# A change to a kernel

A Trainium2 kernel in Tile for eight cores. Each change is traced through the code before it is run; then its result is given, and at the end why.

## The inputs

From the reference program:

~~~python
kernel_name = 'mk_adj_resnorm_d4_adj_r2_aa1e63'
~~~

The reference program's inputs, by name, type and shape, before any split over the cores:

~~~text
x: bfloat16 [2048, 256]
adj: bfloat16 [2048, 2048]
L0_gnn_W: bfloat16 [8, 256, 32]
L0_gnn_b: bfloat16 [8, 32]
L1_gnn_W: bfloat16 [256, 1024]
L1_gnn_a: bfloat16 [4, 512, 1]
L2_gnn_W1: bfloat16 [512, 256]
L2_gnn_b1: bfloat16 [256]
L2_gnn_W2: bfloat16 [512, 256]
L2_gnn_b2: bfloat16 [256]
L3_gnn_W: bfloat16 [256, 256]
~~~

## The kernel

This version passes the check below.

~~~python
import concourse.bass as bass
from concourse import mybir
from concourse.masks import make_identity
BF = mybir.dt.bfloat16
F32 = mybir.dt.float32
ACTF = mybir.ActivationFunctionType
ALU = mybir.AluOpType
AX = mybir.AxisListType
def input_shard_spec():
    return {"adj": (("core_a", "core_b", "hbm"), None)}
def kernel(tc, ins, outs):
    nc = tc.nc
    out = outs[0]
    groups = [list(range(8))]
    x, adj = ins["x"], ins["adj"]
    W0, b0 = ins["L0_gnn_W"], ins["L0_gnn_b"]
    W1, a1 = ins["L1_gnn_W"], ins["L1_gnn_a"]
    W2a, b2a, W2b, b2b = ins["L2_gnn_W1"], ins["L2_gnn_b1"], ins["L2_gnn_W2"], ins["L2_gnn_b2"]
    W3 = ins["L3_gnn_W"]
    with tc.sbuf_pool(name="sb", bufs=1) as sb, tc.sbuf_pool(name="wk", bufs=2) as wk, \
            tc.psum_pool(name="ps", bufs=1) as ps:
        def bank_a(shape, dt=F32):
            return ps.tile(shape, dt, name="pa", tag="a", bufs=4)
        def bank_t(shape, dt=BF):
            return ps.tile(shape, dt, name="pt", tag="t", bufs=2)
        def bank_y():
            return ps.tile([128, 256], F32, name="py", tag="y", bufs=2)
        adj_sb = sb.tile([128, 2, 2048], BF, name="adj_sb")
        x_all = sb.tile([128, 8, 2, 256], BF, name="x_all")
        x_own = sb.tile([128, 2, 256], BF, name="x_own")
        adjv = adj[:, :].rearrange("(p b) j -> p b j", b=2)
        xv = x[:, :].rearrange("(r p f) d -> p r f d", r=8, p=128)
        for g in range(4):
            nc.sync.dma_start(out=adj_sb[:, :, g * 512:(g + 1) * 512], in_=adjv[:, :, g * 512:(g + 1) * 512])
            nc.scalar.dma_start(out=x_all[:, 2 * g:2 * g + 2], in_=xv[:, 2 * g:2 * g + 2])
        W0_sb = sb.tile([128, 2, 8, 32], BF, name="W0_sb")
        for kc in range(2):
            nc.sync.dma_start(out=W0_sb[:, kc], in_=W0[:, kc * 128:(kc + 1) * 128, :].rearrange("h k e -> k h e"))
        pid = nc.sync.partition_id()
        nc.sync.dma_start(out=x_own[:], in_=x[bass.ds(pid * 256, 256), :].rearrange("(p f) d -> p f d", f=2))
        W1_sb = sb.tile([128, 2, 1024], BF, name="W1_sb")
        nc.scalar.dma_start(out=W1_sb[:], in_=W1[:, :].rearrange("(c k) n -> k c n", k=128))
        a16 = sb.tile([16, 128], BF, name="a16")
        nc.sync.dma_start(out=a16[:], in_=a1[:, :, :].flatten().rearrange("(q d) -> q d", d=128))
        bias = sb.tile([1, 3, 256], BF, name="bias")
        for n, bsrc in enumerate((b0[:, :].flatten(), b2a[:], b2b[:])):
            nc.sync.dma_start(out=bias[:, n], in_=bsrc.unsqueeze(0))
        W2a_sb = sb.tile([128, 4, 256], BF, name="W2a_sb")
        W2b_sb = sb.tile([128, 4, 256], BF, name="W2b_sb")
        W3_sb = sb.tile([128, 2, 256], BF, name="W3_sb")
        nc.scalar.dma_start(out=W2a_sb[:], in_=W2a[:, :].rearrange("(c k) n -> k c n", k=128))
        nc.scalar.dma_start(out=W2b_sb[:], in_=W2b[:, :].rearrange("(c k) n -> k c n", k=128))
        nc.scalar.dma_start(out=W3_sb[:], in_=W3[:, :].rearrange("(c k) n -> k c n", k=128))
        ident = sb.tile([128, 128], BF, name="ident")
        make_identity(nc, ident[:])
        identp = sb.tile([128, 2, 256], BF, name="identp")
        nc.vector.memset(identp[:], 0.0)
        for b in range(2):
            nc.vector.tensor_copy(identp[:, b, b * 128:(b + 1) * 128], ident[:])
        ident4 = sb.tile([4, 4], F32, name="ident4")
        nc.vector.tensor_copy(ident4[:], ident[0:4, 0:4])
        ones = sb.tile([128, 128], BF, name="ones")
        nc.vector.memset(ones[:], 1.0)
        eps = sb.tile([128, 1], F32, name="eps")
        nc.vector.memset(eps[:], 1e-5)
        e1_own = sb.tile([128, 2, 258], BF, name="e1_own")
        nc.vector.memset(e1_own[:, :, 256:258], 4.0)
        e2_own = sb.tile([128, 2, 256], BF, name="e2_own")
        e3_own = sb.tile([128, 2, 256], BF, name="e3_own")
        e4_own = sb.tile([128, 2, 256], BF, name="e4_own")
        o_own = sb.tile([128, 2, 256], BF, name="o_own")
        d_own = sb.tile([4, 2, 128], F32, name="d_own")
        E1 = [sb.tile([128, 8, 258], BF, name=f"E1_{b}") for b in range(2)]
        E2 = [sb.tile([128, 8, 256], BF, name=f"E2_{b}") for b in range(2)]
        E3 = [sb.tile([128, 8, 256], BF, name=f"E3_{b}") for b in range(2)]
        E4 = [sb.tile([128, 8, 256], BF, name=f"E4_{b}") for b in range(2)]
        EO = [sb.tile([128, 8, 256], BF, name=f"EO_{b}") for b in range(2)]
        D = sb.tile([4, 8, 256], F32, name="D")
        adjT = sb.tile([128, 16, 2, 128], BF, name="adjT")
        def exchange(pairs):
            with tc.collective(replica_groups=groups, shared_outs=[o[:] for o, _ in pairs], sems=len(pairs)) as cc:
                for sem, (o, i) in zip(cc.sems, pairs):
                    inc = cc.remote_dma_broadcast_einops(o[:], i, remote_sem=sem, repeat="R p f -> S p R f")
                    cc.wait_inc(sem, inc, acquire=[o[:]])
        def aggregate(src, extra=None):
            res = wk.tile([128, 2, 256], BF, name="aggT")
            accs = [bank_a([128, 256]) for _ in range(2)]
            if extra is not None:
                for b in range(2):
                    for dc in range(2):
                        nc.tensor.matmul(accs[dc][:], lhsT=extra[:, b, dc * 128:(dc + 1) * 128], rhs=identp[:, b],
                                         start=(b == 0), stop=False)
            order = [(b, r) for b in range(2) for r in range(8)]
            for n, (b, r) in enumerate(order):
                for dc in range(2):
                    nc.tensor.matmul(accs[dc][:], lhsT=src(r, b)[:, dc * 128:(dc + 1) * 128],
                                     rhs=adjT[:, 2 * r + b].rearrange("p a i -> p (a i)"),
                                     start=(n == 0 and extra is None), stop=(n == 15))
            for dc in range(2):
                if dc == 0:
                    nc.scalar.copy(res[:, dc], accs[dc][:])
                else:
                    nc.vector.tensor_copy(res[:, dc], accs[dc][:])
            return res
        def ln_stats(src, extra_scale=None):
            st = wk.tile([128, 6], F32, name="st", bufs=4)
            mv = wk.tile([128, 2], F32, name="mv", bufs=4)
            lv = wk.tile([128, 1], F32, name="lv", bufs=4)
            rs = wk.tile([128, 1], F32, name="rs", bufs=4)
            nc.vector.bn_stats(st[:], src)
            nc.vector.bn_aggr(mv[:], st[:])
            nc.scalar.activation(lv[:], mv[:, 1:2], ACTF.Ln, bias=eps[:])
            nc.scalar.activation(rs[:], lv[:], ACTF.Exp, scale=-0.5)
            return mv, rs
        def ln_apply(dst, src, mv, rs):
            nc.vector.tensor_scalar(dst, src, mv[:, 0:1], rs[:], ALU.subtract, ALU.mult)
        def transposed(src, name):
            dst = sb.tile([128, 2, 256], BF, name=name)
            pt = bank_t([128, 2, 256])
            for b in range(2):
                for dc in range(2):
                    nc.tensor.transpose(pt[:, dc, b * 128:(b + 1) * 128], src[:, b, dc * 128:(dc + 1) * 128], ident[:])
            nc.vector.tensor_copy(dst[:], pt[:])
            return dst
        for g in range(4):
            pt = bank_t([128, 4, 2, 128])
            for c in range(4):
                cc_ = 4 * g + c
                r, f = cc_ // 2, cc_ % 2
                for b in range(2):
                    nc.tensor.transpose(pt[:, c, b], adj_sb[:, b, r * 256 + f:r * 256 + 256:2], ident[:])
            if g % 2 == 0:
                nc.vector.tensor_copy(adjT[:, 4 * g:4 * g + 4], pt[:])
            else:
                nc.scalar.copy(adjT[:, 4 * g:4 * g + 4], pt[:])
        aggT = aggregate(lambda r, b: x_all[:, r, b])
        for b in range(2):
            y = bank_y()
            nc.tensor.matmul(y[:], lhsT=ident[:], rhs=x_own[:, b], start=True, stop=False)
            nc.tensor.matmul(y[:], lhsT=ones[0:1, :], rhs=bias[:, 0], start=False, stop=False)
            for dc in range(2):
                nc.tensor.matmul(y[:], lhsT=aggT[:, dc, b * 128:(b + 1) * 128],
                                 rhs=W0_sb[:, dc].rearrange("p h e -> p (h e)"), start=False, stop=(dc == 1))
            mv, rs = ln_stats(y[:])
            ln_apply(e1_own[:, b, 0:256], y[:], mv, rs)
        pt = bank_t([128, 16])
        nc.tensor.transpose(pt[:], a16[:], ident[0:16, 0:16])
        aT = sb.tile([128, 16], BF, name="aT")
        nc.vector.tensor_copy(aT[:], pt[:])
        W1T = sb.tile([128, 2, 8, 128], BF, name="W1T")
        for kc in range(2):
            pt = bank_t([128, 8, 128])
            for q in range(8):
                nc.tensor.transpose(pt[:, q], W1_sb[:, kc, q * 128:(q + 1) * 128], ident[:])
            nc.vector.tensor_copy(W1T[:, kc], pt[:])
        pw = bank_a([128, 2, 4, 2])
        for kc in range(2):
            for h in range(4):
                for dc in range(2):
                    nc.tensor.matmul(pw[:, kc, h], lhsT=W1T[:, kc, 2 * h + dc],
                                     rhs=aT[:, 4 * h + dc:4 * h + 4:2], start=(dc == 0), stop=(dc == 1))
        WaD = sb.tile([128, 2, 4], BF, name="WaD")
        WaS = sb.tile([128, 2, 4, 128], BF, name="WaS")
        nc.vector.tensor_copy(WaD[:], pw[:, :, :, 1])
        nc.vector.tensor_copy(WaS[:].rearrange("p c h m -> p (c h) m"),
                              pw[:, :, :, 0].rearrange("p c h -> p (c h)").unsqueeze(2).to_broadcast([128, 8, 128]))
        x1T = transposed(e1_own, "x1T")
        pd = bank_a([4, 256])
        for dc in range(2):
            nc.tensor.matmul(pd[:], lhsT=WaD[:, dc], rhs=x1T[:, dc], start=(dc == 0), stop=(dc == 1))
        nc.vector.tensor_copy(d_own[:].rearrange("h b i -> h (b i)"), pd[:])
        exchange([(E1[0], e1_own[:, 0]), (E1[1], e1_own[:, 1]),
                  (D, d_own[:].rearrange("h b i -> h (b i)"))])
        r_bc = sb.tile([128, 4, 256], BF, name="r_bc")
        for hp in range(2):
            pss = bank_a([128, 2, 256])
            for hh in range(2):
                for dc in range(2):
                    nc.tensor.matmul(pss[:, hh], lhsT=WaS[:, dc, 2 * hp + hh], rhs=x1T[:, dc],
                                     start=(dc == 0), stop=(dc == 1))
            nc.scalar.activation(r_bc[:, 2 * hp:2 * hp + 2], pss[:], ACTF.Exp, scale=0.99)
        eaT = sb.tile([128, 16, 256], BF, name="eaT")
        for g in range(4):
            nc.scalar.activation(eaT[:, 4 * g:4 * g + 4], adjT[:, 4 * g:4 * g + 4].rearrange("p c a i -> p c (a i)"), ACTF.Exp)
        dg = bank_a([128, 2])
        for b in range(2):
            for c in range(16):
                nc.tensor.matmul(dg[:, b:b + 1], lhsT=adjT[:, c, b], rhs=ones[:, 0:1], start=(c == 0), stop=(c == 15))
        dinv = sb.tile([128, 2], F32, name="dinv")
        one1 = sb.tile([128, 1], F32, name="one1")
        nc.vector.memset(one1[:], 1.0)
        nc.scalar.activation(dinv[:], dg[:], ACTF.Ln, bias=one1[:])
        nc.scalar.activation(dinv[:], dinv[:], ACTF.Exp, scale=-0.5)
        pdt = bank_t([128, 16, 4], F32)
        for c in range(16):
            r, b = c // 2, c % 2
            nc.tensor.transpose(pdt[:, c], D[:, r, b * 128:(b + 1) * 128], ident4[:])
        v = sb.tile([128, 16, 4], F32, name="v")
        vp = sb.tile([128, 16, 4], F32, name="vp")
        nc.scalar.activation(v[:], pdt[:], ACTF.Exp)
        nc.scalar.activation(vp[:], pdt[:], ACTF.Exp, scale=0.01)
        y1 = [bank_y() for _ in range(2)]
        for b in range(2):
            nc.tensor.matmul(y1[b][:], lhsT=ident[:], rhs=e1_own[:, b, 0:256], start=True, stop=False)
        corder = [2 * r + f for f in range(2) for r in range(8)]
        for h in range(4):
            po = [bank_a([128, 257]) for _ in range(2)]
            P = wk.tile([128, 16, 256], BF, name="P")
            for g in range(4):
                for n in range(4 * g, 4 * g + 4):
                    c = corder[n]
                    nc.vector.tensor_scalar(P[:, n], r_bc[:, h], v[:, c, h:h + 1], vp[:, c, h:h + 1], ALU.mult, ALU.max)
                f = g // 2
                r0 = (4 * g) % 8
                eav = eaT[:].rearrange("p (r f) i -> p f r i", f=2)[:, f, r0:r0 + 4]
                nc.vector.tensor_tensor(P[:, 4 * g:4 * g + 4], P[:, 4 * g:4 * g + 4], eav, ALU.mult)
                for n in range(4 * g, 4 * g + 4):
                    c = corder[n]
                    for b in range(2):
                        nc.tensor.matmul(po[b][:], lhsT=P[:, n, b * 128:(b + 1) * 128],
                                         rhs=E1[c % 2][:, c // 2, 0:257], start=(n == 0), stop=(n == 15))
            att = wk.tile([128, 2, 256], BF, name="att")
            attT = wk.tile([128, 2, 256], BF, name="attT")
            pt = bank_t([128, 2, 256])
            for b in range(2):
                rz = wk.tile([128, 1], F32, name="rz", bufs=4)
                nc.vector.reciprocal(rz[:], po[b][:, 256:257])
                nc.scalar.activation(att[:, b], po[b][:, 0:256], ACTF.Copy, scale=rz[:])
                for dc in range(2):
                    nc.tensor.transpose(pt[:, dc, b * 128:(b + 1) * 128], att[:, b, dc * 128:(dc + 1) * 128], ident[:])
            nc.scalar.copy(attT[:], pt[:])
            for b in range(2):
                for dc in range(2):
                    nc.tensor.matmul(y1[b][:], lhsT=attT[:, dc, b * 128:(b + 1) * 128],
                                     rhs=W1_sb[:, dc, h * 256:(h + 1) * 256],
                                     start=False, stop=(h == 3 and dc == 1))
        x2f = sb.tile([128, 2, 256], F32, name="x2f")
        for b in range(2):
            mv, rs = ln_stats(y1[b][:])
            ln_apply(e2_own[:, b], y1[b][:], mv, rs)
            nc.vector.tensor_copy(x2f[:, b], e2_own[:, b])
        exchange([(E2[0], e2_own[:, 0]), (E2[1], e2_own[:, 1])])
        x2T = transposed(e2_own, "x2T")
        aggT = aggregate(lambda r, b: E2[b][:, r])
        xh = sb.tile([128, 2, 256], F32, name="xh")
        for b in range(2):
            y = bank_y()
            nc.tensor.matmul(y[:], lhsT=ones[0:1, :], rhs=bias[:, 1], start=True, stop=False)
            for dc in range(2):
                nc.tensor.matmul(y[:], lhsT=x2T[:, dc, b * 128:(b + 1) * 128], rhs=W2a_sb[:, dc], start=False, stop=False)
            for dc in range(2):
                nc.tensor.matmul(y[:], lhsT=aggT[:, dc, b * 128:(b + 1) * 128], rhs=W2a_sb[:, 2 + dc], start=False, stop=(dc == 1))
            nc.scalar.activation(e3_own[:, b], y[:], ACTF.Relu)
            nc.vector.tensor_tensor(xh[:, b], e3_own[:, b], x2f[:, b], ALU.add)
        exchange([(E3[0], e3_own[:, 0]), (E3[1], e3_own[:, 1])])
        hT = transposed(e3_own, "hT")
        aggT = aggregate(lambda r, b: E3[b][:, r])
        x3f = sb.tile([128, 2, 256], F32, name="x3f")
        for b in range(2):
            y = bank_y()
            nc.tensor.matmul(y[:], lhsT=ones[0:1, :], rhs=bias[:, 2], start=True, stop=False)
            for dc in range(2):
                nc.tensor.matmul(y[:], lhsT=hT[:, dc, b * 128:(b + 1) * 128], rhs=W2b_sb[:, dc], start=False, stop=False)
            for dc in range(2):
                nc.tensor.matmul(y[:], lhsT=aggT[:, dc, b * 128:(b + 1) * 128], rhs=W2b_sb[:, 2 + dc], start=False, stop=(dc == 1))
            y3 = wk.tile([128, 256], F32, name="y3")
            nc.vector.scalar_tensor_tensor(y3[:], y[:], 0.0, xh[:, b], ALU.max, ALU.add)
            mv, rs = ln_stats(y3[:])
            rd = wk.tile([128, 1], F32, name="rd")
            nc.vector.tensor_tensor(rd[:], rs[:], dinv[:, b:b + 1], ALU.mult)
            ln_apply(e4_own[:, b], y3[:], mv, rd)
            ln_apply(x3f[:, b], y3[:], mv, rs)
        exchange([(E4[0], e4_own[:, 0]), (E4[1], e4_own[:, 1])])
        aggT = aggregate(lambda r, b: E4[b][:, r], extra=e4_own)
        for b in range(2):
            y = bank_y()
            for dc in range(2):
                nc.tensor.matmul(y[:], lhsT=aggT[:, dc, b * 128:(b + 1) * 128], rhs=W3_sb[:, dc], start=(dc == 0), stop=(dc == 1))
            z = wk.tile([128, 256], F32, name="z")
            nc.scalar.activation(z[:], y[:], ACTF.Relu, scale=dinv[:, b:b + 1])
            y4 = wk.tile([128, 256], F32, name="y4")
            nc.vector.tensor_tensor(y4[:], z[:], x3f[:, b], ALU.add)
            mv, rs = ln_stats(y4[:])
            ln_apply(o_own[:, b], y4[:], mv, rs)
        exchange([(EO[0], o_own[:, 0]), (EO[1], o_own[:, 1])])
        ov = out[:, :].rearrange("(r p f) d -> p r f d", r=8, p=128)
        for b in range(2):
            (nc.sync if b == 0 else nc.scalar).dma_start(out=ov[:, :, b], in_=EO[b][:])
~~~

## The check

Each version is built for the chip and then run in the instruction-level simulator with its race detector on. The run must end, and the outputs must be finite and agree with the reference within bounds. A version can fail by a data race, a semaphore race, a deadlock, NaN or inf, wrong values, a read of memory that it has not written, or a refusal by the build. The simulator fills memory that was never written with NaN and refuses most reads of bytes that still belong to an earlier tile. Tile gives a tile its slot at its first write; tiles of one tag take their slots in the order in which the code first writes them, while other ready work may be reordered; a deadlock over slots is found when the kernel is built.

## Change 1, to the kernel above

~~~diff
--- before.py
+++ after.py
@@ -5,7 +5,8 @@
 F32 = mybir.dt.float32
 ACTF = mybir.ActivationFunctionType
 ALU = mybir.AluOpType
-AX = mybir.AxisListType
+ENG = mybir.EngineType
+XW = 262
 def input_shard_spec():
     return {"adj": (("core_a", "core_b", "hbm"), None)}
 def kernel(tc, ins, outs):
@@ -18,91 +19,88 @@
     W2a, b2a, W2b, b2b = ins["L2_gnn_W1"], ins["L2_gnn_b1"], ins["L2_gnn_W2"], ins["L2_gnn_b2"]
     W3 = ins["L3_gnn_W"]
     with tc.sbuf_pool(name="sb", bufs=1) as sb, tc.sbuf_pool(name="wk", bufs=2) as wk, \
-            tc.psum_pool(name="ps", bufs=1) as ps:
+            tc.psum_pool(name="ps", bufs=1) as ps, \
+            tc.manual_schedule(engines={ENG.PE, ENG.DVE, ENG.Activation}):
         def bank_a(shape, dt=F32):
             return ps.tile(shape, dt, name="pa", tag="a", bufs=4)
         def bank_t(shape, dt=BF):
             return ps.tile(shape, dt, name="pt", tag="t", bufs=2)
         def bank_y():
             return ps.tile([128, 256], F32, name="py", tag="y", bufs=2)
+        a16 = sb.tile([16, 128], BF, name="a16")
+        W1_sb = sb.tile([128, 2, 1024], BF, name="W1_sb")
         adj_sb = sb.tile([128, 2, 2048], BF, name="adj_sb")
         x_all = sb.tile([128, 8, 2, 256], BF, name="x_all")
         x_own = sb.tile([128, 2, 256], BF, name="x_own")
+        W0_sb = sb.tile([128, 2, 8, 32], BF, name="W0_sb")
+        bias = sb.tile([1, 3, 256], BF, name="bias")
+        W2a_sb = sb.tile([128, 4, 256], BF, name="W2a_sb")
+        W2b_sb = sb.tile([128, 4, 256], BF, name="W2b_sb")
+        W3_sb = sb.tile([128, 2, 256], BF, name="W3_sb")
         adjv = adj[:, :].rearrange("(p b) j -> p b j", b=2)
         xv = x[:, :].rearrange("(r p f) d -> p r f d", r=8, p=128)
+        nc.sync.dma_start(out=a16[:], in_=a1[:, :, :].flatten().rearrange("(q d) -> q d", d=128))
+        for kc in range(2):
+            nc.sync.dma_start(out=W1_sb[:, kc], in_=W1[kc * 128:(kc + 1) * 128, :])
         for g in range(4):
             nc.sync.dma_start(out=adj_sb[:, :, g * 512:(g + 1) * 512], in_=adjv[:, :, g * 512:(g + 1) * 512])
-            nc.scalar.dma_start(out=x_all[:, 2 * g:2 * g + 2], in_=xv[:, 2 * g:2 * g + 2])
-        W0_sb = sb.tile([128, 2, 8, 32], BF, name="W0_sb")
+            nc.sync.dma_start(out=x_all[:, 2 * g:2 * g + 2], in_=xv[:, 2 * g:2 * g + 2])
         for kc in range(2):
             nc.sync.dma_start(out=W0_sb[:, kc], in_=W0[:, kc * 128:(kc + 1) * 128, :].rearrange("h k e -> k h e"))
         pid = nc.sync.partition_id()
         nc.sync.dma_start(out=x_own[:], in_=x[bass.ds(pid * 256, 256), :].rearrange("(p f) d -> p f d", f=2))
-        W1_sb = sb.tile([128, 2, 1024], BF, name="W1_sb")
-        nc.scalar.dma_start(out=W1_sb[:], in_=W1[:, :].rearrange("(c k) n -> k c n", k=128))
-        a16 = sb.tile([16, 128], BF, name="a16")
-        nc.sync.dma_start(out=a16[:], in_=a1[:, :, :].flatten().rearrange("(q d) -> q d", d=128))
-        bias = sb.tile([1, 3, 256], BF, name="bias")
         for n, bsrc in enumerate((b0[:, :].flatten(), b2a[:], b2b[:])):
             nc.sync.dma_start(out=bias[:, n], in_=bsrc.unsqueeze(0))
-        W2a_sb = sb.tile([128, 4, 256], BF, name="W2a_sb")
-        W2b_sb = sb.tile([128, 4, 256], BF, name="W2b_sb")
-        W3_sb = sb.tile([128, 2, 256], BF, name="W3_sb")
-        nc.scalar.dma_start(out=W2a_sb[:], in_=W2a[:, :].rearrange("(c k) n -> k c n", k=128))
-        nc.scalar.dma_start(out=W2b_sb[:], in_=W2b[:, :].rearrange("(c k) n -> k c n", k=128))
-        nc.scalar.dma_start(out=W3_sb[:], in_=W3[:, :].rearrange("(c k) n -> k c n", k=128))
+        nc.scalar.preload_act_table_set("natural_log_exp_and_others")
         ident = sb.tile([128, 128], BF, name="ident")
         make_identity(nc, ident[:])
-        identp = sb.tile([128, 2, 256], BF, name="identp")
-        nc.vector.memset(identp[:], 0.0)
-        for b in range(2):
-            nc.vector.tensor_copy(identp[:, b, b * 128:(b + 1) * 128], ident[:])
-        ident4 = sb.tile([4, 4], F32, name="ident4")
-        nc.vector.tensor_copy(ident4[:], ident[0:4, 0:4])
         ones = sb.tile([128, 128], BF, name="ones")
         nc.vector.memset(ones[:], 1.0)
         eps = sb.tile([128, 1], F32, name="eps")
         nc.vector.memset(eps[:], 1e-5)
-        e1_own = sb.tile([128, 2, 258], BF, name="e1_own")
-        nc.vector.memset(e1_own[:, :, 256:258], 4.0)
+        one1 = sb.tile([128, 1], F32, name="one1")
+        nc.vector.memset(one1[:], 1.0)
+        identp = sb.tile([128, 2, 256], BF, name="identp")
+        nc.gpsimd.memset(identp[:], 0.0)
+        for b in range(2):
+            nc.gpsimd.tensor_copy(identp[:, b, b * 128:(b + 1) * 128], ident[:])
+        X32 = sb.tile([128, 4, 2, XW // 2], F32, name="X")
+        X = X32[:].bitcast(BF)
+        nc.gpsimd.memset(X[:, :, :, 257:258], 0.0)
+        x1 = sb.tile([128, 2, 256], BF, name="x1")
         e2_own = sb.tile([128, 2, 256], BF, name="e2_own")
         e3_own = sb.tile([128, 2, 256], BF, name="e3_own")
         e4_own = sb.tile([128, 2, 256], BF, name="e4_own")
         o_own = sb.tile([128, 2, 256], BF, name="o_own")
-        d_own = sb.tile([4, 2, 128], F32, name="d_own")
-        E1 = [sb.tile([128, 8, 258], BF, name=f"E1_{b}") for b in range(2)]
+        EH32 = [[sb.tile([128, 8, XW // 2], F32, name=f"EH{h}_{b}") for b in range(2)] for h in range(4)]
+        EH = [[EH32[h][b][:].bitcast(BF) for b in range(2)] for h in range(4)]
         E2 = [sb.tile([128, 8, 256], BF, name=f"E2_{b}") for b in range(2)]
         E3 = [sb.tile([128, 8, 256], BF, name=f"E3_{b}") for b in range(2)]
         E4 = [sb.tile([128, 8, 256], BF, name=f"E4_{b}") for b in range(2)]
         EO = [sb.tile([128, 8, 256], BF, name=f"EO_{b}") for b in range(2)]
-        D = sb.tile([4, 8, 256], F32, name="D")
         adjT = sb.tile([128, 16, 2, 128], BF, name="adjT")
+        eaT = sb.tile([128, 2, 8, 256], BF, name="eaT")
+        def warm(n, width=256):
+            pt = bank_t([128, 512], F32)
+            for _ in range(n):
+                nc.tensor.matmul(pt[:, 0:width], lhsT=ident[:], rhs=identp[:].rearrange("p b i -> p (b i)")[:, 0:width],
+                                 start=True, stop=True)
         def exchange(pairs):
             with tc.collective(replica_groups=groups, shared_outs=[o[:] for o, _ in pairs], sems=len(pairs)) as cc:
                 for sem, (o, i) in zip(cc.sems, pairs):
                     inc = cc.remote_dma_broadcast_einops(o[:], i, remote_sem=sem, repeat="R p f -> S p R f")
                     cc.wait_inc(sem, inc, acquire=[o[:]])
-        def aggregate(src, extra=None):
+        def agg_mm(accs, src, n, c, extra):
+            for dc in range(2):
+                nc.tensor.matmul(accs[dc][:], lhsT=src[:, dc * 128:(dc + 1) * 128],
+                                 rhs=adjT[:, c].rearrange("p a i -> p (a i)"),
+                                 start=(n == 0 and not extra), stop=(n == 15))
+        def evac_agg(accs):
             res = wk.tile([128, 2, 256], BF, name="aggT")
-            accs = [bank_a([128, 256]) for _ in range(2)]
-            if extra is not None:
-                for b in range(2):
-                    for dc in range(2):
-                        nc.tensor.matmul(accs[dc][:], lhsT=extra[:, b, dc * 128:(dc + 1) * 128], rhs=identp[:, b],
-                                         start=(b == 0), stop=False)
-            order = [(b, r) for b in range(2) for r in range(8)]
-            for n, (b, r) in enumerate(order):
-                for dc in range(2):
-                    nc.tensor.matmul(accs[dc][:], lhsT=src(r, b)[:, dc * 128:(dc + 1) * 128],
-                                     rhs=adjT[:, 2 * r + b].rearrange("p a i -> p (a i)"),
-                                     start=(n == 0 and extra is None), stop=(n == 15))
-            for dc in range(2):
-                if dc == 0:
-                    nc.scalar.copy(res[:, dc], accs[dc][:])
-                else:
-                    nc.vector.tensor_copy(res[:, dc], accs[dc][:])
+            nc.scalar.copy(res[:, 0], accs[0][:])
+            nc.vector.tensor_copy(res[:, 1], accs[1][:])
             return res
-        def ln_stats(src, extra_scale=None):
+        def ln_stats(src):
             st = wk.tile([128, 6], F32, name="st", bufs=4)
             mv = wk.tile([128, 2], F32, name="mv", bufs=4)
             lv = wk.tile([128, 1], F32, name="lv", bufs=4)
@@ -114,35 +112,11 @@
             return mv, rs
         def ln_apply(dst, src, mv, rs):
             nc.vector.tensor_scalar(dst, src, mv[:, 0:1], rs[:], ALU.subtract, ALU.mult)
-        def transposed(src, name):
-            dst = sb.tile([128, 2, 256], BF, name=name)
-            pt = bank_t([128, 2, 256])
-            for b in range(2):
-                for dc in range(2):
-                    nc.tensor.transpose(pt[:, dc, b * 128:(b + 1) * 128], src[:, b, dc * 128:(dc + 1) * 128], ident[:])
-            nc.vector.tensor_copy(dst[:], pt[:])
-            return dst
-        for g in range(4):
-            pt = bank_t([128, 4, 2, 128])
-            for c in range(4):
-                cc_ = 4 * g + c
-                r, f = cc_ // 2, cc_ % 2
-                for b in range(2):
-                    nc.tensor.transpose(pt[:, c, b], adj_sb[:, b, r * 256 + f:r * 256 + 256:2], ident[:])
-            if g % 2 == 0:
-                nc.vector.tensor_copy(adjT[:, 4 * g:4 * g + 4], pt[:])
-            else:
-                nc.scalar.copy(adjT[:, 4 * g:4 * g + 4], pt[:])
-        aggT = aggregate(lambda r, b: x_all[:, r, b])
-        for b in range(2):
-            y = bank_y()
-            nc.tensor.matmul(y[:], lhsT=ident[:], rhs=x_own[:, b], start=True, stop=False)
-            nc.tensor.matmul(y[:], lhsT=ones[0:1, :], rhs=bias[:, 0], start=False, stop=False)
-            for dc in range(2):
-                nc.tensor.matmul(y[:], lhsT=aggT[:, dc, b * 128:(b + 1) * 128],
-                                 rhs=W0_sb[:, dc].rearrange("p h e -> p (h e)"), start=False, stop=(dc == 1))
-            mv, rs = ln_stats(y[:])
-            ln_apply(e1_own[:, b, 0:256], y[:], mv, rs)
+        def transpose_own(dst, src, b):
+            pt = bank_t([128, 2, 128])
+            for dc in range(2):
+                nc.tensor.transpose(pt[:, dc], src[:, b, dc * 128:(dc + 1) * 128], ident[:])
+            nc.vector.tensor_copy(dst[:, :, b * 128:(b + 1) * 128], pt[:])
         pt = bank_t([128, 16])
         nc.tensor.transpose(pt[:], a16[:], ident[0:16, 0:16])
         aT = sb.tile([128, 16], BF, name="aT")
@@ -159,130 +133,209 @@
                 for dc in range(2):
                     nc.tensor.matmul(pw[:, kc, h], lhsT=W1T[:, kc, 2 * h + dc],
                                      rhs=aT[:, 4 * h + dc:4 * h + 4:2], start=(dc == 0), stop=(dc == 1))
-        WaD = sb.tile([128, 2, 4], BF, name="WaD")
-        WaS = sb.tile([128, 2, 4, 128], BF, name="WaS")
-        nc.vector.tensor_copy(WaD[:], pw[:, :, :, 1])
-        nc.vector.tensor_copy(WaS[:].rearrange("p c h m -> p (c h) m"),
-                              pw[:, :, :, 0].rearrange("p c h -> p (c h)").unsqueeze(2).to_broadcast([128, 8, 128]))
-        x1T = transposed(e1_own, "x1T")
-        pd = bank_a([4, 256])
-        for dc in range(2):
-            nc.tensor.matmul(pd[:], lhsT=WaD[:, dc], rhs=x1T[:, dc], start=(dc == 0), stop=(dc == 1))
-        nc.vector.tensor_copy(d_own[:].rearrange("h b i -> h (b i)"), pd[:])
-        exchange([(E1[0], e1_own[:, 0]), (E1[1], e1_own[:, 1]),
-                  (D, d_own[:].rearrange("h b i -> h (b i)"))])
-        r_bc = sb.tile([128, 4, 256], BF, name="r_bc")
-        for hp in range(2):
-            pss = bank_a([128, 2, 256])
-            for hh in range(2):
-                for dc in range(2):
-                    nc.tensor.matmul(pss[:, hh], lhsT=WaS[:, dc, 2 * hp + hh], rhs=x1T[:, dc],
-                                     start=(dc == 0), stop=(dc == 1))
-            nc.scalar.activation(r_bc[:, 2 * hp:2 * hp + 2], pss[:], ACTF.Exp, scale=0.99)
-        eaT = sb.tile([128, 16, 256], BF, name="eaT")
+        Wa = sb.tile([128, 2, 2, 4], BF, name="Wa")
+        nc.vector.tensor_copy(Wa[:], pw[:].rearrange("p c h s -> p c s h"))
+        accs = [bank_a([128, 256]) for _ in range(2)]
+        def adj_tr(g):
+            pt = bank_t([128, 4, 2, 128])
+            for c in range(4):
+                r, f = (4 * g + c) // 2, c % 2
+                for b in range(2):
+                    nc.tensor.transpose(pt[:, c, b], adj_sb[:, b, r * 256 + f:r * 256 + 256:2], ident[:])
+            nc.vector.tensor_copy(adjT[:, 4 * g:4 * g + 4], pt[:])
+        def ea_exp(g):
+            nc.scalar.activation(eaT[:, :, 2 * g:2 * g + 2],
+                                 adjT[:, 4 * g:4 * g + 4].rearrange("p (r f) a i -> p f r (a i)", f=2), ACTF.Exp)
         for g in range(4):
-            nc.scalar.activation(eaT[:, 4 * g:4 * g + 4], adjT[:, 4 * g:4 * g + 4].rearrange("p c a i -> p c (a i)"), ACTF.Exp)
-        dg = bank_a([128, 2])
+            adj_tr(g)
+            if g < 2:
+                ea_exp(g)
+            for c in range(4 * g, 4 * g + 4):
+                agg_mm(accs, x_all[:, c // 2, c % 2], c, c, False)
+        aggT = evac_agg(accs)
+        x1T = sb.tile([128, 2, 256], BF, name="x1T")
+        ys = []
+        for b in range(2):
+            y = bank_y()
+            ys.append(y)
+            nc.tensor.matmul(y[:], lhsT=ident[:], rhs=x_own[:, b], start=True, stop=False)
+            nc.tensor.matmul(y[:], lhsT=ones[0:1, :], rhs=bias[:, 0], start=False, stop=False)
+            for dc in range(2):
+                nc.tensor.matmul(y[:], lhsT=aggT[:, dc, b * 128:(b + 1) * 128],
+                                 rhs=W0_sb[:, dc].rearrange("p h e -> p (h e)"), start=False, stop=(dc == 1))
+        st = [ln_stats(ys[b][:]) for b in range(2)]
+        rb = sb.tile([128, 2, 4], BF, name="rb")
+        vp = sb.tile([128, 2, 4], F32, name="vp")
+        sdr = sb.tile([128, 2, 8], F32, name="sdr")
+        def head_rows(h, b, psd=None):
+            ph = bank_a([128, 256])
+            for dc in range(2):
+                nc.tensor.matmul(ph[:], lhsT=x1T[:, dc, b * 128:(b + 1) * 128],
+                                 rhs=W1_sb[:, dc, h * 256:(h + 1) * 256], start=(dc == 0), stop=(dc == 1))
+            return ph
+        for b in range(2):
+            ln_apply(x1[:, b], ys[b][:], *st[b])
+            transpose_own(x1T, x1, b)
+            psd = bank_t([128, 8], F32)
+            for dc in range(2):
+                nc.tensor.matmul(psd[:], lhsT=x1T[:, dc, b * 128:(b + 1) * 128],
+                                 rhs=Wa[:, dc].rearrange("p s h -> p (s h)"), start=(dc == 0), stop=(dc == 1))
+            ph = head_rows(0, b)
+            nc.vector.tensor_copy(sdr[:, b], psd[:])
+            nc.scalar.activation(vp[:, b], sdr[:, b, 4:8], ACTF.Exp, scale=0.01)
+            if b == 0:
+                nc.scalar.activation(X[:, 0, b, 0:256], ph[:], ACTF.Copy, scale=vp[:, b, 0:1])
+            else:
+                nc.vector.tensor_scalar(X[:, 0, b, 0:256], ph[:], vp[:, b, 0:1], None, ALU.mult)
+            nc.scalar.activation(X32[:, :, b, 129:130], sdr[:, b, 4:8].unsqueeze(2), ACTF.Exp, scale=0.99)
+            nc.vector.tensor_scalar(X[:, :, b, 256:257], vp[:, b].unsqueeze(2), 4.0, None, ALU.mult)
+            nc.vector.tensor_copy(X32[:, :, b, 130:131], sdr[:, b, 4:8].unsqueeze(2))
+            nc.scalar.activation(rb[:, b], sdr[:, b, 0:4], ACTF.Exp, scale=0.99)
+        with tc.collective(replica_groups=groups, shared_outs=[EH32[h][b][:] for h in range(4) for b in range(2)],
+                           sems=8) as cc:
+            def send(h, b):
+                sem = cc.sems[2 * h + b]
+                inc = cc.remote_dma_broadcast_einops(EH32[h][b][:], X32[:, h, b], remote_sem=sem, repeat="R p f -> S p R f")
+                cc.wait_inc(sem, inc, acquire=[EH32[h][b][:]])
+            send(0, 0)
+            send(0, 1)
+            r_bc = sb.tile([128, 4, 256], BF, name="r_bc")
+            for hp in range(2):
+                pr = bank_a([128, 2, 256])
+                for hh in range(2):
+                    for b in range(2):
+                        nc.tensor.matmul(pr[:, hh, b * 128:(b + 1) * 128],
+                                         lhsT=rb[:, b, 2 * hp + hh:2 * hp + hh + 1].to_broadcast([128, 128]),
+                                         rhs=ident[:], start=True, stop=True)
+                nc.vector.tensor_copy(r_bc[:, 2 * hp:2 * hp + 2], pr[:])
+            for h in range(1, 4):
+                for b in range(2):
+                    ph = head_rows(h, b)
+                    nc.scalar.activation(X[:, h, b, 0:256], ph[:], ACTF.Copy, scale=vp[:, b, h:h + 1])
+                    send(h, b)
+                if h < 3:
+                    ea_exp(h + 1)
+        nc.scalar.dma_start(out=W2a_sb[:], in_=W2a[:, :].rearrange("(c k) n -> k c n", k=128))
+        nc.scalar.dma_start(out=W2b_sb[:], in_=W2b[:, :].rearrange("(c k) n -> k c n", k=128))
+        nc.scalar.dma_start(out=W3_sb[:], in_=W3[:, :].rearrange("(c k) n -> k c n", k=128))
+        dg = bank_t([128, 2], F32)
         for b in range(2):
             for c in range(16):
                 nc.tensor.matmul(dg[:, b:b + 1], lhsT=adjT[:, c, b], rhs=ones[:, 0:1], start=(c == 0), stop=(c == 15))
         dinv = sb.tile([128, 2], F32, name="dinv")
-        one1 = sb.tile([128, 1], F32, name="one1")
-        nc.vector.memset(one1[:], 1.0)
         nc.scalar.activation(dinv[:], dg[:], ACTF.Ln, bias=one1[:])
         nc.scalar.activation(dinv[:], dinv[:], ACTF.Exp, scale=-0.5)
-        pdt = bank_t([128, 16, 4], F32)
-        for c in range(16):
-            r, b = c // 2, c % 2
-            nc.tensor.transpose(pdt[:, c], D[:, r, b * 128:(b + 1) * 128], ident4[:])
-        v = sb.tile([128, 16, 4], F32, name="v")
-        vp = sb.tile([128, 16, 4], F32, name="vp")
-        nc.scalar.activation(v[:], pdt[:], ACTF.Exp)
-        nc.scalar.activation(vp[:], pdt[:], ACTF.Exp, scale=0.01)
         y1 = [bank_y() for _ in range(2)]
         for b in range(2):
-            nc.tensor.matmul(y1[b][:], lhsT=ident[:], rhs=e1_own[:, b, 0:256], start=True, stop=False)
-        corder = [2 * r + f for f in range(2) for r in range(8)]
+            nc.tensor.matmul(y1[b][:], lhsT=ident[:], rhs=x1[:, b], start=True, stop=False)
+        pend = None
+        def finish(pend):
+            h, att = pend
+            for b in range(2):
+                nc.tensor.matmul(y1[b][:], lhsT=ident[:], rhs=att[:, b], start=False, stop=(h == 3))
         for h in range(4):
             po = [bank_a([128, 257]) for _ in range(2)]
-            P = wk.tile([128, 16, 256], BF, name="P")
             for g in range(4):
-                for n in range(4 * g, 4 * g + 4):
-                    c = corder[n]
-                    nc.vector.tensor_scalar(P[:, n], r_bc[:, h], v[:, c, h:h + 1], vp[:, c, h:h + 1], ALU.mult, ALU.max)
-                f = g // 2
-                r0 = (4 * g) % 8
-                eav = eaT[:].rearrange("p (r f) i -> p f r i", f=2)[:, f, r0:r0 + 4]
-                nc.vector.tensor_tensor(P[:, 4 * g:4 * g + 4], P[:, 4 * g:4 * g + 4], eav, ALU.mult)
-                for n in range(4 * g, 4 * g + 4):
-                    c = corder[n]
+                f, r0 = g // 2, (4 * g) % 8
+                P = wk.tile([128, 4, 256], BF, name="P", bufs=8)
+                for k in range(4):
+                    nc.vector.tensor_scalar(P[:, k], r_bc[:, h], EH32[h][f][:, r0 + k, 129:130], 1.0,
+                                            ALU.mult, ALU.max)
+                eng = nc.gpsimd if g % 2 == 0 else nc.vector
+                eng.tensor_tensor(P[:], P[:], eaT[:, f, r0:r0 + 4], ALU.mult)
+                for k in range(4):
+                    n = 4 * g + k
                     for b in range(2):
-                        nc.tensor.matmul(po[b][:], lhsT=P[:, n, b * 128:(b + 1) * 128],
-                                         rhs=E1[c % 2][:, c // 2, 0:257], start=(n == 0), stop=(n == 15))
+                        nc.tensor.matmul(po[b][:], lhsT=P[:, k, b * 128:(b + 1) * 128],
+                                         rhs=EH[h][f][:, r0 + k, 0:257], start=(n == 0), stop=(n == 15))
+                if g == 0 and pend is not None:
+                    finish(pend)
             att = wk.tile([128, 2, 256], BF, name="att")
-            attT = wk.tile([128, 2, 256], BF, name="attT")
-            pt = bank_t([128, 2, 256])
             for b in range(2):
                 rz = wk.tile([128, 1], F32, name="rz", bufs=4)
                 nc.vector.reciprocal(rz[:], po[b][:, 256:257])
                 nc.scalar.activation(att[:, b], po[b][:, 0:256], ACTF.Copy, scale=rz[:])
-                for dc in range(2):
-                    nc.tensor.transpose(pt[:, dc, b * 128:(b + 1) * 128], att[:, b, dc * 128:(dc + 1) * 128], ident[:])
-            nc.scalar.copy(attT[:], pt[:])
-            for b in range(2):
-                for dc in range(2):
-                    nc.tensor.matmul(y1[b][:], lhsT=attT[:, dc, b * 128:(b + 1) * 128],
-                                     rhs=W1_sb[:, dc, h * 256:(h + 1) * 256],
-                                     start=False, stop=(h == 3 and dc == 1))
+            pend = (h, att)
+        finish(pend)
         x2f = sb.tile([128, 2, 256], F32, name="x2f")
-        for b in range(2):
-            mv, rs = ln_stats(y1[b][:])
-            ln_apply(e2_own[:, b], y1[b][:], mv, rs)
+        st = [ln_stats(y1[b][:]) for b in range(2)]
+        for b in range(2):
+            ln_apply(e2_own[:, b], y1[b][:], *st[b])
+        exchange([(E2[0], e2_own[:, 0]), (E2[1], e2_own[:, 1])])
+        for b in range(2):
             nc.vector.tensor_copy(x2f[:, b], e2_own[:, b])
-        exchange([(E2[0], e2_own[:, 0]), (E2[1], e2_own[:, 1])])
-        x2T = transposed(e2_own, "x2T")
-        aggT = aggregate(lambda r, b: E2[b][:, r])
+        order = [(f, r) for f in range(2) for r in range(8)]
+        x2T = sb.tile([128, 2, 256], BF, name="x2T")
+        for b in range(2):
+            transpose_own(x2T, e2_own, b)
+        warm(20)
+        accs = [bank_a([128, 256]) for _ in range(2)]
+        ys = [bank_y() for _ in range(2)]
+        for b in range(2):
+            nc.tensor.matmul(ys[b][:], lhsT=ones[0:1, :], rhs=bias[:, 1], start=True, stop=False)
+            for dc in range(2):
+                nc.tensor.matmul(ys[b][:], lhsT=x2T[:, dc, b * 128:(b + 1) * 128], rhs=W2a_sb[:, dc], start=False, stop=False)
+        for n, (f, r) in enumerate(order):
+            agg_mm(accs, E2[f][:, r], n, 2 * r + f, False)
+        aggT = evac_agg(accs)
         xh = sb.tile([128, 2, 256], F32, name="xh")
         for b in range(2):
-            y = bank_y()
-            nc.tensor.matmul(y[:], lhsT=ones[0:1, :], rhs=bias[:, 1], start=True, stop=False)
-            for dc in range(2):
-                nc.tensor.matmul(y[:], lhsT=x2T[:, dc, b * 128:(b + 1) * 128], rhs=W2a_sb[:, dc], start=False, stop=False)
-            for dc in range(2):
-                nc.tensor.matmul(y[:], lhsT=aggT[:, dc, b * 128:(b + 1) * 128], rhs=W2a_sb[:, 2 + dc], start=False, stop=(dc == 1))
-            nc.scalar.activation(e3_own[:, b], y[:], ACTF.Relu)
+            for dc in range(2):
+                nc.tensor.matmul(ys[b][:], lhsT=aggT[:, dc, b * 128:(b + 1) * 128], rhs=W2a_sb[:, 2 + dc], start=False, stop=(dc == 1))
+        nc.scalar.activation(e3_own[:, 0], ys[0][:], ACTF.Relu)
+        nc.vector.tensor_scalar(e3_own[:, 1], ys[1][:], 0.0, None, ALU.max)
+        exchange([(E3[0], e3_own[:, 0]), (E3[1], e3_own[:, 1])])
+        hT = sb.tile([128, 2, 256], BF, name="hT")
+        for b in range(2):
+            transpose_own(hT, e3_own, b)
             nc.vector.tensor_tensor(xh[:, b], e3_own[:, b], x2f[:, b], ALU.add)
-        exchange([(E3[0], e3_own[:, 0]), (E3[1], e3_own[:, 1])])
-        hT = transposed(e3_own, "hT")
-        aggT = aggregate(lambda r, b: E3[b][:, r])
+        warm(20)
+        accs = [bank_a([128, 256]) for _ in range(2)]
+        ys = [bank_y() for _ in range(2)]
+        for b in range(2):
+            nc.tensor.matmul(ys[b][:], lhsT=ones[0:1, :], rhs=bias[:, 2], start=True, stop=False)
+            for dc in range(2):
+                nc.tensor.matmul(ys[b][:], lhsT=hT[:, dc, b * 128:(b + 1) * 128], rhs=W2b_sb[:, dc], start=False, stop=False)
+        for n, (f, r) in enumerate(order):
+            agg_mm(accs, E3[f][:, r], n, 2 * r + f, False)
+        aggT = evac_agg(accs)
         x3f = sb.tile([128, 2, 256], F32, name="x3f")
-        for b in range(2):
-            y = bank_y()
-            nc.tensor.matmul(y[:], lhsT=ones[0:1, :], rhs=bias[:, 2], start=True, stop=False)
-            for dc in range(2):
-                nc.tensor.matmul(y[:], lhsT=hT[:, dc, b * 128:(b + 1) * 128], rhs=W2b_sb[:, dc], start=False, stop=False)
-            for dc in range(2):
-                nc.tensor.matmul(y[:], lhsT=aggT[:, dc, b * 128:(b + 1) * 128], rhs=W2b_sb[:, 2 + dc], start=False, stop=(dc == 1))
-            y3 = wk.tile([128, 256], F32, name="y3")
-            nc.vector.scalar_tensor_tensor(y3[:], y[:], 0.0, xh[:, b], ALU.max, ALU.add)
-            mv, rs = ln_stats(y3[:])
+        y3 = [wk.tile([128, 256], F32, name="y3") for _ in range(2)]
+        st = []
+        for b in range(2):
+            for dc in range(2):
+                nc.tensor.matmul(ys[b][:], lhsT=aggT[:, dc, b * 128:(b + 1) * 128], rhs=W2b_sb[:, 2 + dc], start=False, stop=(dc == 1))
+            nc.vector.scalar_tensor_tensor(y3[b][:], ys[b][:], 0.0, xh[:, b], ALU.max, ALU.add)
+            st.append(ln_stats(y3[b][:]))
+        for b in range(2):
             rd = wk.tile([128, 1], F32, name="rd")
-            nc.vector.tensor_tensor(rd[:], rs[:], dinv[:, b:b + 1], ALU.mult)
-            ln_apply(e4_own[:, b], y3[:], mv, rd)
-            ln_apply(x3f[:, b], y3[:], mv, rs)
+            nc.vector.tensor_tensor(rd[:], st[b][1][:], dinv[:, b:b + 1], ALU.mult)
+            ln_apply(e4_own[:, b], y3[b][:], st[b][0], rd)
         exchange([(E4[0], e4_own[:, 0]), (E4[1], e4_own[:, 1])])
-        aggT = aggregate(lambda r, b: E4[b][:, r], extra=e4_own)
+        for b in range(2):
+            ln_apply(x3f[:, b], y3[b][:], *st[b])
+        accs = [bank_a([128, 256]) for _ in range(2)]
+        for b in range(2):
+            for dc in range(2):
+                nc.tensor.matmul(accs[dc][:], lhsT=e4_own[:, b, dc * 128:(dc + 1) * 128], rhs=identp[:, b],
+                                 start=(b == 0), stop=False)
+        warm(20)
+        for n, (f, r) in enumerate(order):
+            agg_mm(accs, E4[f][:, r], n, 2 * r + f, True)
+        aggT = evac_agg(accs)
+        st, y4 = [], []
         for b in range(2):
             y = bank_y()
             for dc in range(2):
                 nc.tensor.matmul(y[:], lhsT=aggT[:, dc, b * 128:(b + 1) * 128], rhs=W3_sb[:, dc], start=(dc == 0), stop=(dc == 1))
             z = wk.tile([128, 256], F32, name="z")
             nc.scalar.activation(z[:], y[:], ACTF.Relu, scale=dinv[:, b:b + 1])
-            y4 = wk.tile([128, 256], F32, name="y4")
-            nc.vector.tensor_tensor(y4[:], z[:], x3f[:, b], ALU.add)
-            mv, rs = ln_stats(y4[:])
-            ln_apply(o_own[:, b], y4[:], mv, rs)
+            y4.append(wk.tile([128, 256], F32, name="y4"))
+            nc.vector.tensor_tensor(y4[b][:], z[:], x3f[:, b], ALU.add)
+            st.append(ln_stats(y4[b][:]))
+        for b in range(2):
+            ln_apply(o_own[:, b], y4[b][:], *st[b])
         exchange([(EO[0], o_own[:, 0]), (EO[1], o_own[:, 1])])
         ov = out[:, :].rearrange("(r p f) d -> p r f d", r=8, p=128)
         for b in range(2):
-            (nc.sync if b == 0 else nc.scalar).dma_start(out=ov[:, :, b], in_=EO[b][:])
+            nc.sync.dma_start(out=ov[:, :, b], in_=EO[b][:])
~~~

### Trace

1. Hunks in order.
 - Header: `ENG`, `XW = 262`; `AX` goes.
 - `tc.manual_schedule` over PE, DVE, Activation.
 - Loads reordered onto sync; `W1_sb` in two pieces; W2a/W2b/W3 move to a later point on scalar.
 - Constants: `identp` now on gpsimd; new `X32`/`X`, `x1`, eight `EH32` tiles; `eaT` becomes [128, 2, 8, 256]; `e1_own`, `E1`, `D`, `ident4` go.
 - Helpers `warm` (tag t), `agg_mm`, `evac_agg`, `transpose_own`.
 - `Wa` replaces WaD/WaS; adjacency loop interleaves transposes, exps and aggregation; the first layer writes `x1` and `X`.
 - One collective with eight semaphores and compute inside it; `r_bc` from `rb`.
 - Attention loop with `EH`, `P` bufs=8, half its multiplies on gpsimd, `finish`.
 - Later layers: hoisted tiles, `warm(20)`, deferred `ln_apply`. Output DMAs on sync.

2. Names. `AX` had no use. `ident4`, `D`, `v`, `pdt`, `corder`, `transposed` and `aggregate` have no remaining reader. `one1` is written before the Ln that takes it as bias. `W1_sb[:, kc]` from rows kc*128 onward gives the same layout as the old rearrange.

3. Is every byte of an `X32[:, h, b]` row written before its send? A row is 131 fp32, or 262 bf16. Bf16 0:256 comes from the scaled `ph`; 256 from `X[:, :, b, 256:257]`; 257 from the gpsimd memset over all h, b; fp32 129 (bf16 258:260) from the Exp; fp32 130 from the copy of `sdr`. The last four cover all h for each b, and both b trips finish in the code before `send(0, 0)`. For h=1, b=0 the range 0:256 is written immediately before `send(1, 0)`; for h=3, b=1 likewise. No gap remains. Neighbouring (h, b) rows are disjoint, so writing row (1,0) while row (0,0) is being sent touches no shared byte.

4. Can the fp32 view of bf16 pairs look like NaN? Only if the upper bf16 has an all-ones exponent. The upper half of fp32 128 is the 0.0 memset, and the others are finite rows. The DMA moves fp32 to fp32, without a cast.

5. Algebra of the scores. Before: max(e^{0.99s}·e^{d}, e^{0.01d})·ea. Now P = max(e^{0.99s}·e^{0.99d}, 1)·ea, with rows scaled by vp = e^{0.01d}; the product is the same. The denominator column is 4·vp, matching the old 4.0. Does the src/dst order survive? `aT` columns 4h+dc and 4h+dc+2 give s=0 and s=1; `Wa` is "p c s h", so `psd` 0:4 is src and 4:8 is dst. `rb` takes 0:4, `vp` and 129 take 4:8. Consistent.

6. Is `r_bc` right? lhsT[k, m] = rb[k] for every m, and rhs is the identity, so out[m, n] = rb[n]. Four 128-column pieces fill `pr`, 2×256 fp32 = 2048 bytes, one bank. Each is a lone start/stop matmul on its own columns, so clearing the bank's bits harms nothing. The Trainium skill's PSUM page says `first_mm` clears bits and leaves data.

7. Head order. W1 is applied first: `ph` = x1·W1_h, then attention, then `finish` adds `att` through the identity. By associativity this equals attention first. y1 starts with `rhs=x1[:, b]`, start=True; four heads add; stop falls at h=3. Both y banks hold only y1 meanwhile, as `warm`, `dg` and transposes use tag t.

8. `eaT` indices. `ea_exp(g)` writes [:, :, 2g:2g+2], shape 2×2×256, from chunks 4g..4g+3 split (r f). Calls: g=0,1 in the adjacency loop, then h+1=2,3. All eight r are written. The loop reads f=g//2, r0=(4g)%8: g=0 → (0,0), g=1 → (0,4), g=3 → (1,4). `EH[h][f][:, r0 + k]` uses the same r and f. Match.

9. Does a fixed order on three engines form a slot cycle? Tag a: pw, then accs two, then ph(0,0) makes four; ph(0,1) takes pw's slot, released by the `Wa` copy already earlier. The pr pair reuses accs' slots, read in `evac_agg`. Six ph tiles each have their read in the following line. po pairs: at h=2 the slots are those of h=0, whose att copies precede. Tag t: pt then psd in each b trip, copied earlier in code than the next but one; `dg` is read by Ln before `warm`. Tag y: ys, y1, ys, ys, then single y, each pair's last read before the next pair's first write. Every release lies earlier in program order, so the order is acyclic.

10. Work-pool tiles. `att` bufs=2: finish(h-1) at g=0 precedes att(h+1). `P` bufs=8 against four per head. `y3`, two tiles, are last read by the deferred `x3f` applies. mv/rs with bufs=4 hold two live pairs until then, and the next `ln_stats` comes after. Closed.

11. Gpsimd operands. The P multiply, `identp` copies and X memset are SBUF only; PSUM is not touched. The multiply in place names the same AP for in and out. VectorE's multiply takes two SBUF inputs, both starting at partition 0, so the quadrant warning does not apply.

12. Scalars and PSUM inputs. `EH32[...][:, r0 + k, 129:130]` is a fp32 [128,1] pointer with an immediate 1.0: legal. X rows from `ph` have one PSUM tensor input. `tensor_scalar(..., None, ALU.mult)` omits the second op; the printed lines do not show its default.

13. Accumulation groups. The last layer opens accs with `e4_own` against `identp`, then `warm` writes a tag-t bank, then `agg_mm` with extra=True keeps start False. A different bank, so the bits stay set. In `dg` and `pw`, each column group closes before the next start.

14. The large collective. Could its waits block a send? Sends depend on x1T, vp and ph only, never on received `EH` data, and all cores send in one order. The multiplies on gpsimd come after in the code and feed no send of this collective. `cc.wait_inc(sem, inc, acquire=[EH32[h][b][:]])` gives one semaphore per tile, `2 * h + b` running 0..7 with sems=8. What the builder permits inside the context is not shown. The bitcast views `EH` share the acquired tile.

15. Space: EH is 8×4192 bytes, P 16 KiB, E2..EO 32 KiB, the rest moderate; far from the limit.

16. No fault is found. The riskiest new access is PE and DVE reading `EH32`/`EH` through two dtypes, after sends interleaved with compute; `cc.wait_inc(... acquire=[EH32[h][b][:]])` closes it, with step 3 covering the sent bytes. What remains is builder behaviour around the manual order and the open collective. The forecast is a pass.

Verdict before the run: it passes the check (chance of passing: 78 in 100).

### Result

The version passed the check.

## Why change 1 passed

A near version produced NaN or inf:

~~~text
concourse.bass_interp.WorkerFailure: Worker process crashed during simulation: 1 (exit code 1), 4 (exit code 1)
Worker 1 raised bass_rust.NonfiniteError: X_150 has 3 nan elements, 0.0089456106870229%
(The other workers' errors are in this exception's `raised`, and on stderr.)
~~~

From that version to this one (the hunks that bear on the fault; one other is left out):

~~~diff
--- before.py
+++ after.py
@@ -65,5 +65,6 @@
         for b in range(2):
             nc.gpsimd.tensor_copy(identp[:, b, b * 128:(b + 1) * 128], ident[:])
-        X = sb.tile([128, 4, 2, XW], BF, name="X")
+        X32 = sb.tile([128, 4, 2, XW // 2], F32, name="X")
+        X = X32[:].bitcast(BF)
         nc.gpsimd.memset(X[:, :, :, 257:258], 0.0)
         x1 = sb.tile([128, 2, 256], BF, name="x1")
@@ -72,5 +73,6 @@
         e4_own = sb.tile([128, 2, 256], BF, name="e4_own")
         o_own = sb.tile([128, 2, 256], BF, name="o_own")
-        EH = [[sb.tile([128, 8, XW], BF, name=f"EH{h}_{b}") for b in range(2)] for h in range(4)]
+        EH32 = [[sb.tile([128, 8, XW // 2], F32, name=f"EH{h}_{b}") for b in range(2)] for h in range(4)]
+        EH = [[EH32[h][b][:].bitcast(BF) for b in range(2)] for h in range(4)]
         E2 = [sb.tile([128, 8, 256], BF, name=f"E2_{b}") for b in range(2)]
         E3 = [sb.tile([128, 8, 256], BF, name=f"E3_{b}") for b in range(2)]
@@ -186,14 +188,14 @@
             else:
                 nc.vector.tensor_scalar(X[:, 0, b, 0:256], ph[:], vp[:, b, 0:1], None, ALU.mult)
-            nc.scalar.activation(X[:, :, b, 258:260].bitcast(F32), sdr[:, b, 4:8].unsqueeze(2), ACTF.Exp, scale=0.99)
+            nc.scalar.activation(X32[:, :, b, 129:130], sdr[:, b, 4:8].unsqueeze(2), ACTF.Exp, scale=0.99)
             nc.vector.tensor_scalar(X[:, :, b, 256:257], vp[:, b].unsqueeze(2), 4.0, None, ALU.mult)
-            nc.vector.tensor_copy(X[:, :, b, 260:262].bitcast(F32), sdr[:, b, 4:8].unsqueeze(2))
+            nc.vector.tensor_copy(X32[:, :, b, 130:131], sdr[:, b, 4:8].unsqueeze(2))
             nc.scalar.activation(rb[:, b], sdr[:, b, 0:4], ACTF.Exp, scale=0.99)
-        with tc.collective(replica_groups=groups, shared_outs=[EH[h][b][:] for h in range(4) for b in range(2)],
+        with tc.collective(replica_groups=groups, shared_outs=[EH32[h][b][:] for h in range(4) for b in range(2)],
                            sems=8) as cc:
             def send(h, b):
                 sem = cc.sems[2 * h + b]
-                inc = cc.remote_dma_broadcast_einops(EH[h][b][:], X[:, h, b], remote_sem=sem, repeat="R p f -> S p R f")
-                cc.wait_inc(sem, inc, acquire=[EH[h][b][:]])
+                inc = cc.remote_dma_broadcast_einops(EH32[h][b][:], X32[:, h, b], remote_sem=sem, repeat="R p f -> S p R f")
+                cc.wait_inc(sem, inc, acquire=[EH32[h][b][:]])
             send(0, 0)
             send(0, 1)
~~~

The easiest break is a row that carries two dtypes: bf16 0:257 are values, bf16 258:262 are two fp32 words. The code keeps it right with `X32 = sb.tile([128, 4, 2, XW // 2], F32, name="X")` and the send of `X32[:, h, b]` into `EH32[h][b][:]`: source and destination are both F32 views, so words 129 and 130 are seen as the finite fp32 values that they are. Words 0 to 128 are bf16 pairs, whose fp32 exponent lies in the upper half, a finite bf16 or the 0.0 memset.

The near version declared `X` as BF and sent `X[:, h, b]`. The message gives 3 NaN as 0.0089456106870229%, hence 33536 elements, which is 128 × 262: one such bf16 row block; with the name X it fits `X[:, h, b]`, which only the send reads. Read as bf16, the low half of an fp32 is arbitrary mantissa bits; where its exponent bits are all ones with a nonzero fraction it is NaN. There are 256 low halves per block, so 3 hits are plausible.

The deciding rule follows from the message's count: 33536 is the number of bf16 elements, where an fp32 view would have 16768, so the simulator checked the operand's values in the dtype of the view through which the send read it, here BF, as `X[:, h, b]` takes no bitcast. The bytes are the same either way, and the matmul reads only columns `0:257`. Whether the near version would go wrong on a chip is not run; a plain copy moves bytes.

The trace in hindsight. The forecast was right. Step 4 decided it: it asked whether a view of the mixed row could look like NaN and closed that for fp32 pairs; it did not spell out that a bf16 view would fail.

Step 14 is false in "Sends depend on x1T, vp and ph only": each sent row also carries words 129 and 130 from `sdr` and column 257 from the gpsimd memset. Its conclusion stands, as none of these comes from received `EH` data.

Step 4 took the odd bf16 as the upper half with no printed line; the other halves are finite too. The pass settles step 12's doubt about `None` as second operation and steps 14 and 16 on compute inside the open collective and the manual order, for the simulator.

To carry over. When a change packs fp32 words into a row of bf16 values, check the dtype under which each copy or send reads the whole row: here the fp32 view stayed finite, while the bf16 view exposed fp32 low halves as NaN.
